# A change to a kernel

A Trainium2 kernel in raw Bass. Each change is traced through the code before it is run; then its result is given, and at the end why.

## The inputs

The reference program's inputs, by name, type and shape:

~~~text
x: float32 [32, 128, 256]
ctx_1024: float32 [32, 128, 256]
condB_tau: float32 [32]
fside_BxS2_0: float32 [32, 128]
condB_pt: float32 [32]
_lenS2: int32 [32]
L0_xcond_Wq: float32 [256, 256]
L0_xcond_bq: float32 [256]
L0_xcond_Wk: float32 [256, 256]
L0_xcond_bk: float32 [256]
L0_xcond_Wv: float32 [256, 256]
L0_xcond_bv: float32 [256]
L0_xcond_Wo: float32 [256, 256]
L0_xcond_bo: float32 [256]
L0_ffn_gate: float32 [256, 8]
L0_ffn_W1: float32 [8, 256, 1024]
L0_ffn_b1: float32 [8, 1024]
L0_ffn_W2: float32 [8, 1024, 256]
L0_ffn_b2: float32 [8, 256]
L0_ffn_Ws1: float32 [256, 1024]
L0_ffn_bs1: float32 [1024]
L0_ffn_Ws2: float32 [1024, 256]
L0_ffn_bs2: float32 [256]
L1_xcond_Wq: float32 [256, 256]
L1_xcond_bq: float32 [256]
L1_xcond_Wk: float32 [256, 256]
L1_xcond_bk: float32 [256]
L1_xcond_Wv: float32 [256, 256]
L1_xcond_bv: float32 [256]
L1_xcond_Wo: float32 [256, 256]
L1_xcond_bo: float32 [256]
L1_ffn_w_gate: float32 [1024, 256]
L1_ffn_w_up: float32 [1024, 256]
L1_ffn_w_down: float32 [256, 1024]
L2_xcond_W_a: float32 [256, 256]
L2_xcond_W_c: float32 [256, 512]
L2_ffn_bn_gamma: float32 [256]
L2_ffn_bn_beta: float32 [256]
L2_ffn_w_q: float32 [2048, 256]
L2_ffn_keys_p: float32 [8, 64, 2, 128]
L2_ffn_down: float32 [16384, 256]
L2_ffn_up: float32 [16384, 256]
L3_xcond_Wq: float32 [256, 256]
L3_xcond_bq: float32 [256]
L3_xcond_Wk: float32 [256, 256]
L3_xcond_bk: float32 [256]
L3_xcond_Wv: float32 [256, 256]
L3_xcond_bv: float32 [256]
L3_xcond_Wo: float32 [256, 256]
L3_xcond_bo: float32 [256]
L3_ffn_gate_w: float32 [8, 256]
L3_ffn_expert_w: float32 [8, 256, 256]
~~~

## The kernel

This version passes the check below. Parts that the changes do not touch are left out, as marked.

~~~python
from contextlib import ExitStack
import concourse.bass as bass
from concourse import mybir
ALU = mybir.AluOpType
ACT = mybir.ActivationFunctionType
F32 = mybir.dt.float32
BF16 = mybir.dt.bfloat16
F16 = mybir.dt.float16
I32 = mybir.dt.int32
U32 = mybir.dt.uint32
AX_X = mybir.AxisListType.X
P = 128
TILES = 32
D = 256
KC = D // P
# ... lines 16 to 18 left out
G = 4
GT = G * P
GROUPS = TILES // G
# ... lines 22 to 82 left out
def at_start(t, n):
    return isinstance(t, int) and t < n
# ... lines 85 to 92 left out
def is_last(g):
    return isinstance(g, int) and g == GROUPS - 1
def attention(nc, keep, tag, w, ctxT, following, load_first=False, integers=None):
    with ExitStack() as ctx:
# ... lines 97 to 134 left out
        ps_m = bank("m")
# ... lines 136 to 141 left out
        k_full, k_taken, k_ready = sem("k_full"), sem("k_taken"), sem("k_ready")
        xn_ready, xt_full, xt_taken = sem("xn_ready"), sem("xt_full"), sem("xt_taken")
        q_full, q_taken = sem("q_full"), sem("q_taken")
        v_full, v_taken = sem("v_full"), sem("v_taken")
        s_full, max_ready, p_ready = sem("s_full"), sem("max_ready"), sem("p_ready")
        t_full, t_taken = sem("t_full"), sem("t_taken")
        o_full, den_ready, o_taken = sem("o_full"), sem("den_ready"), sem("o_taken")
        y_full, y_taken, tmp_ready, x_ready = sem("y_full"), sem("y_taken"), sem("tmp_ready"), sem("x_ready")
        row_link = sem("row_link")
        ctx_v = ctxT.rearrange("(k p) n -> p k n", p=P)
        block = ctx.enter_context(nc.Block())
        @block.sync
        def _(sp):
            def load(g):
                s = g % 2
                sp.dma_start(ctx_t[:, s, :, :], ctx_v[:, :, g * GT:(g + 1) * GT]).then_inc(ctx_loaded[s], 16)
                sp.dma_start(tau[:, s, :], keep["tau"][:, g * GT:(g + 1) * GT]).then_inc(ctx_loaded[s], 16)
                sp.dma_start(delta[:, s, :], keep["delta"][:, g * GT:(g + 1) * GT]).then_inc(ctx_loaded[s], 16)
            load(0)
            if load_first:
                w.load(sp)
            load(1)
            following.load(sp)
            for g in range(2, GROUPS):
                sp.wait_ge(v_full, 2 * (g - 2) + 2)
                sp.wait_ge(k_ready, KC * (g - 2) + KC)
                sp.wait_ge(delta_ready, g - 1)
                load(g)
        @block.scalar
        def _(act):
            def keys(g, c, src):
                n = g * KC + c
                act.wait_ge(k_full, n + 1)
                if not at_start(n, 2):
                    act.wait_ge(k_ready, n - 1)
                act.activation(kraw[:, c % 2, :], src, ACT.Identity, bias=bk[:, c:c + 1]).then_inc(k_taken, 1)
            def norm(g):
                for u in range(G):
                    t = g * G + u
                    ins = act.activation(xn[:, u:u + 1, :], X[:, t:t + 1, :], ACT.Identity,
                                         scale=rstd[:, t:t + 1], bias=nmr[:, t:t + 1])
                ins.then_inc(xn_ready, 1)
            def columns(g, n, src):
                act.wait_ge(xt_full, g * 2 + n + 1)
                act.activation(xnT[:, :, n * 256:(n + 1) * 256], src.rearrange("p (k n) -> p k n", k=KC),
                               ACT.Copy).then_inc(xt_taken, 1)
            def queries(g, s, c, src):
                act.wait_ge(q_full, g * KC + c + 1)
                for e in range(2):
                    ins = act.activation(qT[:, s, e, c, :], src, ACT.Identity, scale=marks[:, e:e + 1],
                                         bias=bq4[:, e, c:c + 1])
                ins.then_inc(q_taken, 1)
            def values(g, s, n, src):
                act.wait_ge(v_full, g * 2 + n + 1)
                pairs = v[:, s, n * HEADS:(n + 1) * HEADS, :].rearrange("p a (b e) -> p a b e", b=3)
                act.activation(pairs[:, :, 0:3:2, :], src.rearrange("p (a b e) -> p a b e", b=2, e=DK),
                               ACT.Copy).then_inc(v_taken, 1)
            def exps(t, j):
                act.wait_ge(t_full, t * 4 + j + 1)
                act.activation(pT[:, 4 * j:4 * j + 4, :], ps_t[j % 2][:, :].rearrange("p (h n) -> p h n", h=4),
                               ACT.Exp).then_inc(t_taken, 1)
            def outputs(t, parity):
                act.wait_ge(y_full, t + 1)
                if not at_start(t, 2):
                    act.wait_ge(x_ready, t - 1)
                act.activation(y[:, parity, :], ps_m[:, 0:D], ACT.Copy).then_inc(y_taken, 1)
            def group(g, s):
                more = not is_last(g)
# ... lines 210 to 238 stand in the diff
                        integers.rounded(act, 2 * (t - ROUND_FROM))
                        integers.rounded(act, 2 * (t - ROUND_FROM) + 1)
            act.activation(rstd[:, :], MV[:, :, 1], ACT.Sqrt, bias=keep["eps"][:, 0:1]).then_inc(rstd_sq, 1)
            w.wait(act)
            for c in range(KC):
                keys(0, c, s_banks[c])
            act.wait_ge(norm_ready, 1)
            norm(0)
            values(0, 0, 0, ps_o[:, :])
            values(0, 0, 1, ps_m[:, :])
            for n in range(2):
                columns(0, n, ps_t[n][:, :])
# ... lines 251 to 256 stand in the diff
        @block.gpsimd
        def _(pool):
            def split(g, s):
                link = Tally(delta_link, g, 5)
                if not at_start(g, 1):
                    pool.wait_ge(delta_ready, g)
                pool.wait_ge(ctx_loaded[s], (g - s) * 24 + 48)
                for n, part in enumerate((delta[:, s, :], rest[:, :])):
                    link.inc(pool.tensor_copy(piece[:, n, :], part))
                    pool.wait_ge(link.sem, link.base + link.n)
                    link.inc(pool.tensor_tensor(piece[:, 2 + n, :], piece[:, n, :],
                                                marks[:, 2 + n:3 + n].broadcast_to([P, GT]), ALU.mult))
                    pool.wait_ge(link.sem, link.base + link.n)
                    ins = pool.tensor_tensor(rest[:, :] if n == 0 else delta3[:, s, :], part, piece[:, 2 + n, :], ALU.add)
                    if n == 0:
                        link.inc(ins)
                        pool.wait_ge(link.sem, link.base + link.n)
                ins.then_inc(delta_ready, 1)
                link.close()
            def keys(g, s, c):
                pool.wait_ge(k_taken, g * KC + c + 1)
                pool.tensor_tensor(kT[:, s, c, :], kraw[:, c % 2, :], tau[:, s, :], ALU.mult).then_inc(k_ready, 1)
            def rows(t, parity):
                x = X[:, t:t + 1, :]
                if not at_start(t, 2):
                    pool.wait_ge(x_ready, t - 1)
                pool.tensor_tensor(tmp[:, parity:parity + 1, :], x,
                                   bo2[:, :].rearrange("p (a n) -> p a n", a=1), ALU.add).then_inc(tmp_ready, 1)
                pool.wait_ge(tmp_ready, t + 1)
                pool.wait_ge(y_taken, t + 1)
                pool.tensor_tensor(x, y[:, parity, :].rearrange("p (a n) -> p a n", a=1),
                                   tmp[:, parity:parity + 1, :], ALU.add).then_inc(x_ready, 1)
            def group(g, s):
# ... lines 290 to 301 stand in the diff
            for c in range(KC):
                keys(0, 0, c)
            pool.wait_ge(bo_taken, 1)
            groups(pool, group)
            for t in (TILES - 2, TILES - 1):
                rows(t, t % 2)
        @block.tensor
        def _(pe):
            def keys(g, s, c, dst):
                if c == 0:
                    pe.wait_ge(ctx_loaded[s], (g - s) * 24 + 48)
                for k in range(KC):
                    ins = pe.matmul(dst, wk[:, k, c * P:(c + 1) * P], ctx_t[:, s, k, :], start=(k == 0),
                                    stop=(k == KC - 1))
                ins.then_inc(k_full, 1)
            def columns(g, n, dst):
                pe.wait_ge(xn_ready, g + 1)
                for u in (2 * n, 2 * n + 1):
                    for k in range(KC):
                        at = k * 256 + (u % 2) * P
                        ins = pe.transpose(dst[:, at:at + P], xn[:, u, k * P:(k + 1) * P], ident[:, :])
                ins.then_inc(xt_full, 1)
            def queries(g, c, dst):
                pe.wait_ge(xt_taken, g * 2 + 2)
                for k in range(KC):
                    ins = pe.matmul(dst, wq[:, k, c * P:(c + 1) * P], xnT[:, k, :], start=(k == 0),
                                    stop=(k == KC - 1))
                ins.then_inc(q_full, 1)
            def values(s, n, dst):
                for u in range(2):
                    at = (2 * n + u) * P
                    for k in range(KC):
                        ins = pe.matmul(dst[:, u * D:(u + 1) * D], ctx_t[:, s, k, at:at + P], wv[:, k, :],
                                        start=(k == 0), stop=(k == KC - 1))
                ins.then_inc(v_full, 1)
            def scores(g, s, u):
                t = g * G + u
                if not at_start(t, 1):
                    pe.wait_ge(p_ready, t * 2)
                if u == 0:
                    pe.wait_ge(delta_ready, g + 1)
                    pe.wait_ge(q_taken, g * KC + KC)
                    pe.wait_ge(k_ready, g * KC + KC)
                at = slice(u * P, (u + 1) * P)
                for r in range(4):
                    row = slice(32 * r, 32 * r + 3)
                    each = delta3[row, s, at].rearrange("p (a n) -> p a n", a=1).broadcast_to([3, 4, P])
                    pe.matmul(ps_s[:, r, :, :], ones_h[row, :], each, start=True, stop=False, skip_group_check=True)
                for c in range(KC):
                    for e in range(2):
                        for r in range(4):
                            row = slice(32 * r, 32 * r + 32)
                            ins = pe.matmul(ps_s[:, r, 2 * c + e, :], qT[row, s, e, c, at], kT[row, s, c, at],
                                            start=False, stop=True, skip_group_check=True)
                ins.then_inc(s_full, 1)
            def turn_probs(t, parity, j):
                pe.wait_ge(p_ready, t * 2 + j // 2 + 1)
                if not (at_start(t, 1) and j < 2):
                    pe.wait_ge(t_taken, t * 4 + j - 1)
                for c in range(4):
                    ins = pe.transpose(ps_t[j % 2][:, c * P:(c + 1) * P], probs[:, parity, j, c, :], ident[:, :])
                ins.then_inc(t_full, 1)
            def weighted_values(g, s, u, j):
                t = g * G + u
                if j == 0:
                    if not at_start(t, 1):
                        pe.wait_ge(o_taken, t)
                    if u == 0:
                        pe.wait_ge(v_taken, g * 2 + 2)
                pe.wait_ge(t_taken, t * 4 + j + 1)
                at, half = j // 2 * P, j % 2 * DK
                for c in range(4):
                    pair = u * HEADS // 2 + 4 * (j // 2) + c
                    pe.matmul(ps_o[32 * c:32 * c + 32, at:at + P], v[:, s, pair, half:half + 32], pT[:, 4 * j + c, :],
                              start=(j == 0), stop=(j % 2 == 1), skip_group_check=True)
                for c in range(4):
                    ins = pe.matmul(ps_o[32 * c:32 * c + 32, D + at:D + at + P], ones[:, half:half + 32],
                                    pT[:, 4 * j + c, :], start=False, stop=(j % 2 == 1), skip_group_check=True)
                if j == 3:
                    ins.then_inc(o_full, 1)
            def output_rows(t, parity):
                pe.wait_ge(o_taken, t + 1)
# ... lines 384 to 452 stand in the diff
            pe.wait_ge(bvw_ready, 2)
            for k in range(KC):
                ins = pe.matmul(ps_m[:, 0:D], bvw[:, k, :], wo[:, k, :], start=(k == 0), stop=(k == KC - 1))
            ins.then_inc(bo_full, 1)
            values(0, 0, ps_o[:, :])
            pe.wait_ge(bo_taken, 1)
            values(0, 1, ps_m[:, :])
            for n in range(2):
                columns(0, n, ps_t[n][:, :])
            for c in range(KC):
                queries(0, c, s_banks[2 + c])
            pe.wait_ge(zero_ready, 4)
            scores(0, 0, 0)
            groups(pe, group)
            for t in (TILES - 2, TILES - 1):
                pe.wait_ge(y_taken, t)
                output_rows(t, t % 2)
        @block.vector
        def _(dve):
            def softmax(t, parity):
                dve.wait_ge(s_full, t + 1)
                halves = [ps_s[:, :, 2 * n:2 * n + 2, :] for n in range(2)]
                maxima = [mx[:, 8 * n:8 * n + 8].rearrange("p (r c) -> p r c", c=2) for n in range(2)]
                for n in range(2):
                    dve.tensor_reduce(maxima[n], halves[n], AX_X, ALU.max).then_inc(max_ready, 1)
                if not at_start(t, 2):
                    dve.wait_ge(t_full, t * 4 - 4)
                for n in range(2):
                    dve.wait_ge(max_ready, t * 2 + n + 1)
                    dve.tensor_tensor(probs[:, parity, 2 * n:2 * n + 2, :, :].rearrange("p c r n -> p r c n"), halves[n],
                                      mx[:, 8 * n:8 * n + 8].rearrange("p (r c a) -> p r c a", c=2, a=1).broadcast_to(
                                          [P, 4, 2, P]), ALU.subtract).then_inc(p_ready, 1)
            def divide(t, parity):
                dve.wait_ge(o_full, t + 1)
                dve.reciprocal(rden[:, :], ps_o[:, D:2 * D]).then_inc(den_ready, 1)
                if not at_start(t, 2):
                    dve.wait_ge(y_full, t - 1)
                dve.wait_ge(den_ready, t + 1)
                dve.tensor_tensor(oT[:, parity, :, :], ps_o[:, 0:D].rearrange("p (k n) -> p k n", k=KC),
                                  rden[:, :].rearrange("p (k n) -> p k n", k=KC), ALU.mult).then_inc(o_taken, 1)
            def row_stats(t):
                link = Tally(row_link, t, 2)
                dve.wait_ge(x_ready, t + 1)
                finish_rows(dve, keep, link, t, bst)
                link.close()
            def group(g, s):
                for u in range(G):
# ... lines 500 to 509 stand in the diff
                        integers.limited(dve, (t - ROUND_FROM - 5) // 4)
            dve.memset(v[:, :, :, DK:2 * DK], 0.0).then_inc(zero_ready, 1)
            ones_v = ones[:, :].rearrange("p (a b) -> p a b", a=3)
            dve.memset(ones_v[:, 1, :], 0.0).then_inc(zero_ready, 1)
            dve.memset(ones_v[:, 0:3:2, :], 1.0).then_inc(zero_ready, 1)
            dve.memset(ones_h[:, :], 1.0 / DK ** 0.5).then_inc(zero_ready, 1)
            w.wait(dve)
            for k in range(KC):
                dve.tensor_scalar(bvw[:, k, :], ident[:, :], 0.0, bv[:, k:k + 1], ALU.mult, ALU.add).then_inc(bvw_ready, 1)
            for e in range(2):
                ins = dve.tensor_scalar(bq4[:, e, :], bq[:, :], marks[:, e:e + 1], None, ALU.mult)
            ins.then_inc(bias_ready, 1)
            dve.wait_ge(rstd_sq, 1)
            dve.reciprocal(rstd[:, :], rstd[:, :]).then_inc(rstd_ready, 1)
            dve.wait_ge(rstd_ready, 1)
            dve.scalar_tensor_tensor(nmr[:, :], MV[:, :, 0], -1.0, rstd[:, :], ALU.mult, ALU.mult).then_inc(norm_ready, 1)
            dve.wait_ge(bo_full, 1)
            dve.tensor_tensor(bo2[:, :], ps_m[:, 0:D], bo[:, :], ALU.add).then_inc(bo_taken, 1)
            softmax(0, 0)
            groups(dve, group)
            divide(TILES - 1, (TILES - 1) % 2)
            for t in (TILES - 2, TILES - 1):
                row_stats(t)
INNER = 1024
ROUND = 12582912.0
TOTALS_AT = 4 * G + 1
ROUND_FROM = TOTALS_AT + 1
class BitWeights:
    names = ("gate", "up", "down")
    def __init__(self, nc, keep, w):
        self.stack = ExitStack()
        self.w = w
        self.raw = [w.at[n] for n in self.names]
        def sb(name, shape, dt=F32):
            return self.stack.enter_context(nc.sbuf_tensor(f"bq_{name}", shape, dt, side="right"))
        self.wb = {n: sb(n, [P, KC * INNER], BF16) for n in self.names}
        self.sized = sb("sized", [P, KC * INNER])
        self.ones = sb("ones", [P, P])
        self.asum = sb("asum", [P, 3])
        self.wmean = sb("wmean", [P, 4])
        self.wscale = sb("wscale", [P, 3])
        self.shift = sb("shift", [P, 2])
        self.consts, self.sums_ready, self.summed = (
            keep["semaphore"]("bq_consts"), keep["semaphore"]("bq_sums_ready"), keep["semaphore"]("bq_summed"))
        self.mean_link, self.scales_ready = keep["semaphore"]("bq_mean_link"), keep["semaphore"]("bq_scales_ready")
        self.shifted, self.whole, self.clipped = (
            keep["semaphore"]("bq_shifted"), keep["semaphore"]("bq_whole"), keep["semaphore"]("bq_clipped"))
    def constants(self, pool):
        pool.memset(self.ones[:, :], 1.0).then_inc(self.consts, 1)
        pool.memset(self.wmean[:, :], 0.0).then_inc(self.consts, 1)
        pool.memset(self.shift[:, 0:1], ROUND).then_inc(self.consts, 1)
        pool.memset(self.shift[:, 1:2], -ROUND).then_inc(self.consts, 1)
    def magnitudes(self, act, n):
        if n == 0:
            self.w.wait(act)
        else:
            act.wait_ge(self.sums_ready, n)
        act.activation(self.sized[:, :], self.raw[n][:, :], ACT.Abs,
                       accum_out=self.asum[:, n:n + 1]).then_inc(self.sums_ready, 1)
    def totals(self, pe, dst):
        pe.wait_ge(self.consts, 4)
        pe.wait_ge(self.sums_ready, 3)
        pe.matmul(dst, self.ones[:, :], self.asum[:, :], start=True, stop=True,
                  skip_group_check=True).then_inc(self.summed, 1)
    def scales(self, dve, src):
        dve.wait_ge(self.consts, 4)
        dve.wait_ge(self.summed, 1)
        dve.tensor_scalar(self.wmean[:, 0:3], src, 1.0 / (D * INNER), 1e-5, ALU.mult, ALU.max).then_inc(
            self.mean_link, 1)
        dve.wait_ge(self.mean_link, 1)
# ... lines 580 to 612 left out
def shared_ffn(nc, keep, w, probs, idx, row_dram, sum_dram, load_held, following):
# ... lines 614 to 618 left out
    with ExitStack() as ctx:
# ... lines 620 to 635 left out
        before = sb("before", [P, P])
# ... lines 637 to 730 left out
        def _(act):
            layer_norm_scale(act, None, keep, rstd, rstd_sq, rstd_done)
            w.wait(act)
            def columns(g):
                for i in range(2):
                    first.wait_full(act, g, f"xt{i}")
                    at = g * GT + i * 256
                    first.take(act.activation(xnT[:, :, at:at + 256],
                                              first.bank(f"xt{i}")[:, :].rearrange("p (k n) -> p k n", k=KC),
                                              ACT.Copy), f"xt{i}")
            columns(0)
            for g in range(GROUPS):
                for c in range(HCH):
# ... lines 744 to 746 left out
                    if g == 0 and c < GROUPS - 1:
                        columns(c + 1)
# ... lines 749 to 752 left out
        def _(pe):
# ... lines 754 to 756 left out
            def columns(g):
                for i in range(2):
                    first.claim(pe, g, f"xt{i}")
                    for u in (2 * i, 2 * i + 1):
                        pe.wait_ge(xn_ready, g * G + u + 1)
                        for k in range(KC):
                            at = k * 256 + (u % 2) * P
                            ins = pe.transpose(first.bank(f"xt{i}")[:, at:at + P], row[:, g % 2, u, k * P:(k + 1) * P],
                                               ident[:, :])
                    first.filled(ins)
# ... lines 767 to 797 left out
            columns(0)
            for i in range(2):
                first.wait_taken(pe, 0, f"xt{i}")
            for g in range(GROUPS):
                for c in range(HCH):
# ... lines 803 to 807 left out
                    if g == 0:
                        if c < GROUPS - 1:
                            columns(c + 1)
# ... lines 811 to 830 left out
        def _(dve):
            layer_norm_scale(None, dve, keep, rstd, rstd_sq, rstd_done)
            w.wait(dve)
            def norm(g):
                if g >= 2:
                    dve.wait_ge(row_stored[g % 2], g // 2 * 16)
                    first.wait_full(dve, g - 2, "xt1")
                for u in range(G):
                    t = g * G + u
                    dve.tensor_scalar(row[:, g % 2, u, :], X[:, t, :], MV[:, t, 0:1], rstd[:, t:t + 1], ALU.subtract,
                                      ALU.mult).then_inc(xn_ready, 1)
# ... lines 842 to 975 left out
            for g in range(GROUPS):
                norm(g)
# ... lines 978 to 998 left out
def routed_ffn(nc, keep, w, held, idx, row_dram, sum_dram):
    tag = "ro"
    with ExitStack() as ctx:
# ... lines 1002 to 1063 left out
        def _(act):
            def columns(e):
                for n in range(2):
                    first.wait_full(act, e, f"xt{n}")
                    first.take(act.activation(xnT[:, :, n * 256:(n + 1) * 256],
                                              first.bank(f"xt{n}")[:, :].rearrange("p (k n) -> p k n", k=KC),
                                              ACT.Copy), f"xt{n}")
            def turn(i, last):
                for s in range(2):
# ... lines 1073 to 1078 left out
                    if not (last and s == 1):
                        columns(e + 1)
            columns(0)
# ... lines 1082 to 1084 left out
        def _(pe):
            for r in (first, main):
                r.start_empty(pe)
            def columns(e, s, arrived):
                pe.wait_ge(gathered[s], arrived)
                for n in range(2):
                    first.claim(pe, e, f"xt{n}")
                    for u in (2 * n, 2 * n + 1):
                        for k in range(KC):
                            at = k * 256 + (u % 2) * P
                            ins = pe.transpose(first.bank(f"xt{n}")[:, at:at + P],
                                               row[:, s, u, k * P:(k + 1) * P], ident[:, :])
                    first.filled(ins)
            def turn(i, last):
                for s in range(2):
# ... lines 1100 to 1109 left out
                    for u in range(SLOTS):
# ... lines 1111 to 1117 left out
                        if u == 1 and not (last and s == 1):
                            columns(e + 1, 1 - s, (i + s + 1) * 16 * SLOTS)
            columns(0, 0, 16 * SLOTS)
# ... lines 1121 to 1153 left out
def bit_ffn(nc, keep, integers, following):
    tag = "bf"
    with ExitStack() as ctx:
# ... lines 1157 to 1161 left out
        wmean = integers.wmean
        wg = integers.wb["gate"][:, :].rearrange("p (k n) -> p k n", k=KC)
        wu = integers.wb["up"][:, :].rearrange("p (k n) -> p k n", k=KC)
        wd = integers.wb["down"][:, :].rearrange("p (k n) -> p k n", k=INNER // P)
        shift = integers.shift
# ... lines 1167 to 1192 left out
        def _(act):
            def norm(t):
                act.activation(xn[:, t % 2, :], X[:, t, :], ACT.Identity, scale=rstd[:, t:t + 1],
                               bias=nmr[:, t:t + 1]).then_inc(xn_ready, 1)
# ... lines 1197 to 1217 left out
            norm(0)
            norm(1)
# ... lines 1220 to 1222 left out
            norm(2)
            for t in range(TILES):
# ... lines 1225 to 1229 left out
                if t + 3 < TILES:
                    norm(t + 3)
                h_columns(t)
        @block.tensor
        def _(pe):
# ... lines 1235 to 1268 left out
            pe.wait_ge(integers.clipped, 3)
# ... lines 1270 to 1281 left out
        def _(dve):
# ... lines 1283 to 1323 left out
            for t in range(TILES):
                s, more = t % 2, t + 2 < TILES
# ... lines 1326 to 1335 left out
                if more:
# ... lines 1337 to 1350 left out
                if more:
# ... lines 1352 to 1361 left out
def windowed_attention(nc, keep, w, ctxT, following):
    tag = "wa"
    with ExitStack() as ctx:
# ... lines 1365 to 1417 left out
        def _(act):
# ... lines 1419 to 1430 left out
            def columns(g):
                if g >= 2:
                    ys.wait_full(act, g - 2, "y1")
                for n in range(2):
                    xt.wait_full(act, g, f"xt{n}")
                    xt.take(act.activation(xnT[:, g % 2, :, n * 256:(n + 1) * 256],
                                           xt.bank(f"xt{n}")[:, :].rearrange("p (k n) -> p k n", k=KC),
                                           ACT.Copy), f"xt{n}")
# ... lines 1439 to 1447 left out
            def exps(g):
                act.wait_ge(mx_ready, g + 1)
                for u in range(G):
                    act.activation(sc[:, u, :], sc[:, u, :], ACT.Exp, bias=mx[:, u:u + 1],
                                   accum_out=den[:, u:u + 1]).then_inc(exp_ready, 1)
# ... lines 1453 to 1462 left out
            columns(0)
# ... lines 1464 to 1466 left out
            exps(0)
            products(1)
            columns(1)
            distances(1)
            for g in range(GROUPS):
                turned_weights(g)
                if g + 1 < GROUPS:
                    exps(g + 1)
                tanhs(g)
                if g + 2 < GROUPS:
                    products(g + 2)
                    columns(g + 2)
                    distances(g + 2)
        @block.tensor
        def _(pe):
# ... lines 1482 to 1500 left out
            def columns(g):
                for n in range(2):
                    xt.claim(pe, g, f"xt{n}")
                    for u in (2 * n, 2 * n + 1):
                        pe.wait_ge(xn_ready, g * G + u + 1)
                        for k in range(KC):
                            at = k * 256 + (u % 2) * P
                            ins = pe.transpose(xt.bank(f"xt{n}")[:, at:at + P], xn[:, u, k * P:(k + 1) * P],
                                               ident[:, :])
                    xt.filled(ins)
# ... lines 1511 to 1543 left out
            columns(0)
            scores(0)
            products(1)
            columns(1)
            for g in range(GROUPS):
# ... lines 1549 to 1552 left out
                if g + 2 < GROUPS:
                    products(g + 2)
                    columns(g + 2)
        @block.vector
        def _(dve):
            def norm(g):
                if g >= 1:
                    xt.wait_full(dve, g - 1, "xt1")
                for u in range(G):
                    t = g * G + u
                    dve.tensor_scalar(xn[:, u:u + 1, :], X[:, t:t + 1, :], MV[:, t, 0:1],
                                      rstd[:, t:t + 1], ALU.subtract, ALU.mult).then_inc(xn_ready, 1)
# ... lines 1565 to 1612 left out
            norm(0)
# ... lines 1614 to 1622 left out
            norm(1)
# ... lines 1624 to 1626 left out
            for g in range(GROUPS):
                if g + 2 < GROUPS:
                    norm(g + 2)
# ... lines 1630 to 1637 left out
PK_HEADS = 8
PK_KEYS = 64
# ... lines 1640 to 1649 left out
PAIRS = TILES // 2
UNITS = ECH // 2
def product_key_experts(nc, keep, w, experts_w, x_dram):
    tag = "pk"
    with ExitStack() as ctx:
# ... lines 1655 to 1698 left out
        keys = act_h[:, 1, 2 * PK_HEADS:2 * PK_HEADS + 4, :].rearrange("p a (b c) -> p (a b) c", c=PK_KEYS)
# ... lines 1700 to 1730 left out
        def _(sp):
            for g in range(GROUPS):
# ... lines 1733 to 1735 left out
                if g == 1:
                    for dst, src in ((wq, w["wq"]), (keys, w["keys"]), (gamma[:, :], w["gamma"]),
# ... lines 1738 to 1767 left out
        def _(act):
# ... lines 1769 to 1772 left out
            def norm(t):
                for k in range(KC):
                    ins = act.activation(xb[:, t % 2, k, :], XT[:, t // 2, k, t % 2 * P:(t % 2 + 1) * P], ACT.Identity,
                                         scale=bn[:, k, 0:1], bias=bn[:, k, 1:2])
                ins.then_inc(xb_ready, 1)
            def columns(g):
                act.wait_ge(x_stored[g], 16)
                for n in range(2):
                    at = g * G + 2 * n
                    xt.wait_full(act, g, f"xt{n}")
                    xt.take(act.activation(X[:, at:at + 2, :].rearrange("p a n -> p (a n)"), xt.bank(f"xt{n}")[:, :],
                                           ACT.Copy), f"xt{n}")
            layer_norm_scale(act, None, keep, rstd, rstd_sq, None)
            for g in range(GROUPS):
                columns(g)
# ... lines 1788 to 1796 left out
            norm(0)
            for c in range(GROUPS - 1, UNITS):
                hidden(0, c)
            for t in range(TILES):
                p, s = t // 2, t % 2
                if t + 1 < TILES:
                    norm(t + 1)
# ... lines 1804 to 1813 left out
        def _(pe):
            for r in (sims, cols, tail, hid, wts, xt):
                r.start_empty(pe)
            def columns(g):
                for n in range(2):
                    xt.claim(pe, g, f"xt{n}")
                    for u in (2 * n, 2 * n + 1):
                        pe.wait_ge(xn_ready, g * G + u + 1)
                        for k in range(KC):
                            at = k * D + (u % 2) * P
                            ins = pe.transpose(xt.bank(f"xt{n}")[:, at:at + P], xn[:, u, k * P:(k + 1) * P],
                                               ident[:, :])
                    xt.filled(ins)
            def fold(k, half):
                if k == 0 and half == 0:
                    pe.wait_ge(w_loaded, 64)
                for c in range(half * PK_HEADS, (half + 1) * PK_HEADS):
                    at = (c % PK_HEADS) * PK_KEYS
                    ins = pe.matmul(ps_w[2 * k + half][:, at:at + PK_KEYS], wq[:, c, k * P:(k + 1) * P],
                                    keys[:, c, :], start=True, stop=True)
# ... lines 1834 to 1864 left out
            def tile(t):
                p, s = t // 2, t % 2
                more, ahead = t + 1 < TILES, p + 1 < PAIRS
                if more:
# ... lines 1869 to 1891 left out
                for c in range(ECH):
                    if more and c == PICKED_AT:
# ... lines 1894 to 1898 left out
            for g in range(GROUPS):
                columns(g)
# ... lines 1901 to 1914 left out
        def _(dve):
            PICK_LINKS, ROW_LINKS = 14, 2
            def norm(g):
                for u in range(G):
                    t = g * G + u
                    if g:
                        xt.wait_full(dve, g - 1, f"xt{u // 2}")
                    dve.tensor_scalar(xn[:, u, :], X[:, t, :], MV[:, t, 0:1], rstd[:, t:t + 1], ALU.subtract,
                                      ALU.mult).then_inc(xn_ready, 1)
# ... lines 1924 to 2014 left out
            def experts(t, s, more):
                dve.wait_ge(sigs_ready, t + 1)
                for b in range(HOT_BUFS - 1):
                    spread(t, b)
                    if b == 1 and not at_start(t, 1):
                        read_sums(t - 1)
                for b in range(NB):
# ... lines 2022 to 2026 left out
                    if more and b == 0:
# ... lines 2028 to 2040 left out
            def turn(i, last):
                for s in range(2):
                    t = i * 2 + s
                    more = not (last and s == 1)
                    experts(t, s, more)
                    if more:
                        picks(t + 1)
                    if not at_start(t, 1):
                        finish(t - 1)
            layer_norm_scale(None, dve, keep, rstd, rstd_sq, setup)
            for g in range(GROUPS):
                norm(g)
# ... lines 2053 to 2077 left out
def top2_experts(nc, keep, w, out):
    tag = "mo"
    with ExitStack() as ctx:
# ... lines 2081 to 2129 left out
        def _(act):
# ... lines 2131 to 2138 left out
            def turn(g, s, more):
                if more:
# ... lines 2141 to 2145 left out
        def _(pe):
# ... lines 2147 to 2149 left out
            def columns(g):
                for n in range(2):
                    first.claim(pe, g, f"xt{n}")
                    for u in (2 * n, 2 * n + 1):
                        pe.wait_ge(xn_ready, g * G + u + 1)
                        for k in range(KC):
                            at = k * 256 + (u % 2) * P
                            ins = pe.transpose(first.bank(f"xt{n}")[:, at:at + P], xn[:, u, k * P:(k + 1) * P],
                                               ident[:, :])
                    first.filled(ins)
# ... lines 2160 to 2170 left out
            def turn(g, s, more):
                for u in range(G):
                    if u == 1 and more:
                        columns(g + 1)
                    if u == 2 and more:
# ... lines 2176 to 2183 left out
            columns(0)
# ... lines 2185 to 2187 left out
        def _(dve):
# ... lines 2189 to 2191 left out
            def norm(g):
                if not (isinstance(g, int) and g == 0):
                    first.wait_full(dve, g - 1, "xt1")
                for u in range(G):
                    t = g * G + u
                    dve.tensor_scalar(xn[:, u:u + 1, :], X[:, t:t + 1, :], MV[:, t, 0:1],
                                      rstd[:, t:t + 1], ALU.subtract, ALU.mult).then_inc(xn_ready, 1)
# ... lines 2199 to 2237 left out
            def turn(g, s, more):
                link = Tally(sum_link, g, 4 * G)
                if more:
                    norm(g + 1)
                dve.wait_ge(stored, g * 16 + 16)
                for u in range(G):
                    t = g * G + u
                    if u == 2 and more:
# ... lines 2246 to 2262 left out
            norm(0)
            weights(0, 0)
            turns(dve, turn)
def build(nc, a, out):
    with ExitStack() as ctx:
# ... lines 2268 to 2348 left out
        integers = BitWeights(nc, keep, bit_w)
        attention(nc, keep, "a1", att_w, a["ctxT"], bit_w, integers=integers)
# ... lines 2351 to 2354 left out
        bit_ffn(nc, keep, integers, win_w)
        integers.free()
# ... lines 2357 to 2364 left out
        product_key_experts(nc, keep, {
            "wq": a["L2_w_q"].rearrange("(c p) n -> p c n", p=P), "keys": a["L2_keys"], "gamma": a["L2_gamma"],
# ... lines 2367 to 2429 left out
~~~

## The check

Each version is built for the chip and then run in the instruction-level simulator with its race detector on. The run must end, and the outputs must be finite and agree with the reference within bounds. A version can fail by a data race, a semaphore race, a deadlock, NaN or inf, wrong values, a read of memory that it has not written, or a refusal by the build. The simulator fills memory that was never written with NaN and refuses most reads of bytes that still belong to an earlier tile. The race detector takes semaphore waits and drains, with what follows from them, as order. Queue order serves between TensorE's matmuls and transposes, except in the row-tile case below; on another engine it does not order a compute instruction's write after an earlier compute instruction's read, whatever the distance. It also counts as data races, when nothing orders them, two engines on one PSUM bank and 32-partition quadrant, reads included; two matmuls from different row tiles of one tiling mode into one bank and quadrant; and two Pool instructions in which different Q7 cores both read or both write the same 16 partitions, the cores being counted from each operand's start partition. A wait on an engine's compute instruction covers its earlier compute instructions. Most reads of SBUF or PSUM bytes last written under another tensor's name are refused, padding included.

## Change 1, to the kernel above

~~~diff
--- before.py
+++ after.py
@@ -210,29 +210,28 @@
                 m = ps_m[:, :]
                 for u in range(G):
                     t = g * G + u
+                    if more and u == 0:
+                        columns(g + 1, 0, m)
+                    if more and u in (1, 2):
+                        keys(g + 1, u - 1, m)
+                    if more and u == 3:
+                        values(g + 1, 1 - s, 0, m)
+                    if more and t == 0:
+                        columns(g + 1, 1, m)
+                    exps(t, 0)
+                    exps(t, 1)
                     if not at_start(t, 2):
                         outputs(t - 2, u % 2)
-                    exps(t, 0)
-                    exps(t, 1)
-                    if more and u == 0:
-                        keys(g + 1, 0, m)
-                    if more and u == 1:
-                        columns(g + 1, 0, m)
-                    if more and u == 2:
-                        queries(g + 1, 1 - s, 0, m)
-                    if more and u == 3:
-                        values(g + 1, 1 - s, 0, m)
                     exps(t, 2)
                     exps(t, 3)
-                    if more and u == 0:
-                        keys(g + 1, 1, m)
-                        norm(g + 1)
-                    if more and u == 1:
+                    if more and u == 0 and t:
                         columns(g + 1, 1, m)
-                    if more and u == 2:
-                        queries(g + 1, 1 - s, 1, m)
+                    if more and u in (1, 2):
+                        queries(g + 1, 1 - s, u - 1, m)
                     if more and u == 3:
                         values(g + 1, 1 - s, 1, m)
+                        if g + 2 < GROUPS:
+                            norm(g + 2)
                     if integers and g == 3 and u < 3:
                         integers.magnitudes(act, u)
                     if integers and 0 <= t - ROUND_FROM < 12:
@@ -251,6 +250,7 @@
             act.wait_ge(bias_ready, 1)
             for c in range(KC):
                 queries(0, 0, c, s_banks[2 + c])
+            norm(1)
             groups(act, group)
             for t in (TILES - 2, TILES - 1):
                 outputs(t, t % 2)
@@ -290,12 +290,12 @@
                 more = not is_last(g)
                 for u in range(G):
                     t = g * G + u
+                    if more and u in (1, 2):
+                        keys(g + 1, 1 - s, u - 1)
                     if not at_start(t, 2):
                         rows(t - 2, u % 2)
                     if more and u == 0:
-                        keys(g + 1, 1 - s, 0)
                         split(g + 1, 1 - s)
-                        keys(g + 1, 1 - s, 1)
             if integers:
                 integers.constants(pool)
             split(0, 0)
@@ -384,69 +384,72 @@
                 for k in range(KC):
                     ins = pe.matmul(ps_m[:, 0:D], oT[:, parity, k, :], wo[:, k, :], start=(k == 0), stop=(k == KC - 1))
                 ins.then_inc(y_full, 1)
-            def m_after_y(t):
+            def first_filler(g, s, u, m):
+                if u == 0:
+                    pe.wait_ge(v_taken, g * 2 + 2)
+                    columns(g + 1, 0, m)
+                elif u == 1:
+                    pe.wait_ge(xt_taken, g * 2 + 4)
+                    keys(g + 1, 1 - s, 0, m)
+                elif u == 2:
+                    pe.wait_ge(q_taken, g * KC + KC + 1)
+                    keys(g + 1, 1 - s, 1, m)
+                else:
+                    pe.wait_ge(q_taken, g * KC + 2 * KC)
+                    values(1 - s, 0, m)
+            def after_first_filler(g, u):
+                if u == 0:
+                    pe.wait_ge(xt_taken, g * 2 + 3)
+                elif u == 3:
+                    pe.wait_ge(v_taken, g * 2 + 3)
+                else:
+                    pe.wait_ge(k_taken, g * KC + KC + u)
+            def second_filler(g, s, u, m):
+                t = g * G + u
                 if at_start(t, 2):
-                    pe.wait_ge(v_taken, 2)
-                    if t == 1:
-                        pe.wait_ge(k_taken, 2 * KC)
+                    after_first_filler(g, u)
                 else:
                     pe.wait_ge(y_taken, t - 1)
+                if u == 0:
+                    columns(g + 1, 1, m)
+                elif u == 3:
+                    values(1 - s, 1, m)
+                else:
+                    queries(g + 1, u - 1, m)
             def group(g, s):
                 more = not is_last(g)
                 m = ps_m[:, :]
                 for u in range(G):
                     t = g * G + u
-                    if not at_start(t, 2):
-                        if u == 0:
-                            pe.wait_ge(v_taken, g * 2 + 2)
-                        elif not more:
-                            pe.wait_ge(y_taken, t - 2)
-                        elif u == 1:
-                            pe.wait_ge(k_taken, g * KC + 2 * KC)
-                        elif u == 2:
-                            pe.wait_ge(xt_taken, g * 2 + 4)
-                        else:
-                            pe.wait_ge(q_taken, g * KC + 2 * KC)
-                        output_rows(t - 2, u % 2)
+                    if t == 0:
+                        first_filler(g, s, u, m)
+                        second_filler(g, s, u, m)
                     if u < G - 1:
                         scores(g, s, u + 1)
                     elif more:
                         scores(g + 1, 1 - s, 0)
-                    if integers and t == TOTALS_AT:
-                        m_after_y(t)
-                        integers.totals(pe, ps_m[:, D:D + 3])
+                    if more and t:
+                        first_filler(g, s, u, m)
                     turn_probs(t, u % 2, 0)
                     turn_probs(t, u % 2, 1)
-                    if integers and t == TOTALS_AT:
-                        pe.wait_ge(integers.mean_link, 1)
-                    if more:
-                        m_after_y(t)
-                        if u == 0:
-                            keys(g + 1, 1 - s, 0, m)
-                        elif u == 1:
-                            columns(g + 1, 0, m)
-                        elif u == 2:
-                            queries(g + 1, 0, m)
+                    if not at_start(t, 2):
+                        if more:
+                            after_first_filler(g, u)
+                        elif u == 0:
+                            pe.wait_ge(v_taken, g * 2 + 2)
                         else:
-                            values(1 - s, 0, m)
+                            pe.wait_ge(y_taken, t - 2)
+                        output_rows(t - 2, u % 2)
                     turn_probs(t, u % 2, 2)
                     turn_probs(t, u % 2, 3)
-                    weighted_values(g, s, u, 0)
-                    weighted_values(g, s, u, 1)
-                    if more and u == 0:
-                        pe.wait_ge(k_taken, g * KC + KC + 1)
-                        keys(g + 1, 1 - s, 1, m)
-                    if more and u == 1:
-                        pe.wait_ge(xt_taken, g * 2 + 3)
-                        columns(g + 1, 1, m)
-                    if more and u == 2:
-                        pe.wait_ge(q_taken, g * KC + KC + 1)
-                        queries(g + 1, 1, m)
-                    if more and u == 3:
-                        pe.wait_ge(v_taken, g * 2 + 3)
-                        values(1 - s, 1, m)
-                    weighted_values(g, s, u, 2)
-                    weighted_values(g, s, u, 3)
+                    if integers and t == TOTALS_AT:
+                        pe.wait_ge(y_taken, t - 1)
+                        integers.totals(pe, ps_m[:, D:D + 3])
+                        pe.wait_ge(integers.mean_link, 1)
+                    if more and t:
+                        second_filler(g, s, u, m)
+                    for j in range(4):
+                        weighted_values(g, s, u, j)
             w.wait(pe)
             for c in range(KC):
                 keys(0, 0, c, s_banks[c])
@@ -500,10 +503,10 @@
                     t = g * G + u
                     if not at_start(t, 1):
                         divide(t - 1, (u + 1) % 2)
+                    if not (is_last(g) and u == G - 1):
+                        softmax(t + 1, (u + 1) % 2)
                     if integers and t == TOTALS_AT:
                         integers.scales(dve, ps_m[:, D:D + 3])
-                    if not (is_last(g) and u == G - 1):
-                        softmax(t + 1, (u + 1) % 2)
                     if not at_start(t, 2):
                         row_stats(t - 2)
                     if integers and t >= ROUND_FROM + 5 and (t - ROUND_FROM - 5) % 4 == 0:
~~~

### Trace

1. Hunks in order.
- ACT `group`: reorders the readers of `ps_m` (`columns`, `keys`, `values`, `queries`, `outputs`). `norm` moves from `norm(g + 1)` at u=0 to `norm(g + 2)` at u=3. Touches `xn`, `xnT`, `kraw`, `qT`, `v`, `y`.
- ACT prologue: adds `norm(1)` after `queries(0, 0, c, ...)`. Touches `xn`, `xn_ready`.
- Pool `group`: `keys(g + 1, 1 - s, u - 1)` at u=1,2, ahead of `rows`. Touches `kT`, `kraw`, `tau`, `k_ready`.
- PE `group`: `first_filler`, `after_first_filler`, `second_filler` replace `m_after_y`; `output_rows` and `totals` move. Touches `ps_m`, `ps_o`, `ps_s`, `ps_t`.
- DVE `group`: `integers.scales` moves after `softmax(t + 1)`.

2. Order on `ps_m`, PE against ACT, at t=0. PE: waits `v_taken` 2 (prologue `values(0, 0, 1, ps_m)` read), `columns(1, 0)`, then `after_first_filler` waits `xt_taken` 3, `columns(1, 1)`. ACT: `columns(1, 0)` needs `xt_full` 3, `columns(1, 1)` needs 4, both before `exps(0, 0)`. The prologue gave two increments of each, so the values fit.

3. t=1. PE: `xt_taken` 4, `keys(1, 1, 0)` (`k_full` 3); `second_filler` with `at_start(1, 2)` waits `k_taken` 0+2+1=3, then `queries(1, 0)`. ACT: `keys(1, 0)` gives `k_taken` 3, `queries(1, 1, 0)` gives `q_taken` 3. t=2. PE: `q_taken` 3, `keys(1, 1, 1)`, `k_taken` 4, `output_rows(0)`, `y_taken` 1, `queries(1, 1)`. t=3: `q_taken` 4, `values(1, 0)`, `v_taken` 3, `output_rows(1)`, `y_taken` 2, `values(1, 1)`. t=4 (g=1, u=0): `v_taken` 4, `columns(2, 0)`, `xt_taken` 5, `output_rows(2)`, `y_taken` 3, `columns(2, 1)`. t=5: `xt_taken` 6. Every write to `ps_m` waits for the reader of the one before, in ACT's order.

4. Last group, g=7. t=28 waits `v_taken` 16, reached by `values(7, 1, 1)` at t=27. t=29 waits `y_taken` 27, from `outputs(26)` at t=28. The tail waits `y_taken` t. Closed.

5. `totals` at t=17 (g=4, u=1). PE waits `y_taken` 16, from `outputs(15)`, which follows ACT `keys(5, 0)`. It writes `ps_m[:, 256:259]`, then waits `mean_link` 1 before `queries(5, 0)`. Does DVE reach `scales`? DVE at t=17 runs `divide(16)` (`o_full` 17, from t=16), `softmax(18)` (`s_full` 19, `t_full` 68), then `scales`. PE issues `scores` of tile 18 and all four `turn_probs(17)` (`t_full` up to 72) before `totals`. No cycle, and the bank is not read by ACT meanwhile.

6. `xn`, single buffer. `norm(1)` overwrites what PE `columns(0, n)` transposes read; ACT waited `xt_full` 2 in the prologue, which covers both. `norm(g + 2)` at u=3 follows ACT's wait for `xt_full` 2g+4 at u=0. `xn_ready` reaches g+2 in order, matching `pe.wait_ge(xn_ready, g + 1)`. Closed.

7. `X` tiles in `norm(g + 2)`: read at u=3 of group g; Pool `rows` writes them after `y_taken` t+1, an ACT increment later than the `norm`. The earlier read only widens the gap.

8. `xnT`, single buffer. ACT `columns(g + 1, 0)` overwrites what PE `queries(g, c)` read. It waits `xt_full` 2g+3, a PE instruction later than those matmuls, and a wait on an engine's compute instruction covers its earlier compute instructions. For g=0 the prologue queries precede too. PE `queries(g + 1)` waits `xt_taken` 2g+4. Closed.

9. `qT[:, 1 - s]` at u=1: last readers are `scores` of group g-1, the last issued at tile 4g-2, before `q_full`. `kT[:, 1 - s]` on Pool: `k_taken` follows `k_full`, later than those scores. `v[:, 1 - s]` at u=3 is written after `v_full`, later than `weighted_values` of g-1. `kraw` keeps `act.wait_ge(k_ready, n - 1)`: n=2 needs 1, n=4 needs 3 (Pool at t=1).

10. `tau[:, 1 - s]` read by Pool `keys`: `split(g + 1)` at u=0 waits `ctx_loaded[1 - s]` before both `keys` calls, and PE `keys` with c=0 waits as well. `values(1 - s, 0)` at u=3 reads `ctx_t` after that PE wait at u=1. SP `load(g)` waits `v_full` 2(g-2)+2, covering the earlier `keys`. For `load(2)`: `v_full` 2, `k_ready` 2, `delta_ready` 1, all prologue. `load(g + 1)` needs only counts from group g-1. No cycle.

11. Pool progress. At t=1 `keys(1, 1, 0)` needs `k_taken` 3, ACT's first step of t=1. At t=2 `keys(1, 1, 1)`, then `rows(0)` needs `y_taken` 1. ACT `outputs(t - 2)` waits `x_ready` t-3, from `rows(t - 4)` two tiles back. `scores(g + 1, 0)` at u=3 needs `k_ready` 2g+4 (Pool u=2), `q_taken` 2g+4 (ACT u=2, after PE's u=2 `second_filler`), `delta_ready` g+2. All come earlier.

12. PE against ACT inside a tile. PE `turn_probs(t, 2)` waits `t_taken` 4t+1, from `exps(t, 0)`. ACT `outputs(t - 2)` stands before `exps(t, 2)` and needs `y_full` t-1; PE issues `output_rows` before `turn_probs(t, 2)`. `output_rows(t - 2)` needs `o_taken` t-1, from `divide(t - 2)` at DVE tile t-1. `first_filler` stands after `scores(t + 1)`, which waits `p_ready` 2t+2 from `softmax(t)`, run at DVE tile t-1. `turn_probs(t, 0)` waits `t_taken` 4t-1. No cycle.

13. `pT`: `exps(t, j)` overwrites what `weighted_values(t - 1, j)` read. It waits `t_full` 4t+j+1, and all four `weighted_values(t - 1)` precede `turn_probs(t, 0)` on PE. Closed.

14. `oT` and `ps_o`. `divide(t)` waits `y_full` t-1, from `output_rows(t - 2)`, issued in PE tile t before `weighted_values(t)`. `weighted_values(t, 0)` waits `o_taken` t; `divide(t - 1)` needs `y_full` t-2 from tile t-1. For t=0 it waits `v_taken` 2, covering ACT's prologue read of `ps_o`.

15. Row tiles. `scores` writes `ps_s[:, r]` by row tile, unchanged. At t=0 `scores(0, 0, 1)` waits `p_ready` 2. `ps_t` first use in `turn_probs(0, 0)` has no `t_taken` wait; the prologue `queries` waited `xt_taken` 2, covering ACT's reads of `ps_t`.

16. Prologue `norm(1)` on ACT needs `norm_ready`, waited before `norm(0)`. Prologue PE `scores(0, 0, 0)` needs `q_taken` 2, issued before `norm(1)`. `norm(0)` and `norm(1)` write the same `xn` on one engine, ordered through `xn_ready` 1, PE `columns(0)`, `xt_full`. ACT writes to `y[:, parity]` keep their `x_ready` wait.

17. Build. `t == 0`, `and t` and `g + 2 < GROUPS` need g as a Python integer, or an expression that permits them. The body of `groups` is left out. The printed, unchanged lines `g == 3`, `0 <= t - ROUND_FROM < 12` and `t == TOTALS_AT` branch on concrete values with `integers` set; the other `attention` call, if any, is also left out. Operands and engines are unchanged; no space is added.

18. Weighing. No printed access lacks an order and no wait cycle appears. The riskiest new accesses are `norm(g + 2)` on the single `xn`, closed by `act.wait_ge(xt_full, g * 2 + n + 1)` at u=0, and `totals` on `ps_m`, closed by `pe.wait_ge(y_taken, t - 1)` and `mean_link`. The forecast is a pass.

Verdict before the run: it passes the check (chance of passing: 80 in 100).

### Result

The version passed the check. It also gave the right result on a Trainium2 chip.

## Why change 1 passed

A near version failed with a data race:

~~~text
PsumBankConflict: PSUM bank conflict (core 0): Activation READ(a1_ps_m) and the earlier PE WRITE(a1_ps_m) both use PSUM bank 7, partitions 0-31, and nothing orders them: the earlier instruction is PE instruction #5039 and engine Activation is only synchronized with PE instructions through #5038.
Prior Instruction I-10656 :  PE Matmult wait:S[bq_sums_ready]>=3 out=[dt.float32@a1_ps_m_set+256:[[512, 128], [1, 3]]] in=[dt.float32@bq_asum_set:[[3, 128], [1, 3]], dt.float32@bq_ones_set:[[128, 128], [1, 128]]] start_tensor_calc=True stop_tensor_calc=True tile_size=(128, 128) tile_position=(0, 0)  update:S[bq_summed]++1
[cut]
~~~

From that version to this one:

~~~diff
--- before.py
+++ after.py
@@ -441,9 +441,9 @@
                             pe.wait_ge(y_taken, t - 2)
                         output_rows(t - 2, u % 2)
-                    if integers and t == TOTALS_AT:
-                        integers.totals(pe, ps_m[:, D:D + 3])
                     turn_probs(t, u % 2, 2)
                     turn_probs(t, u % 2, 3)
                     if integers and t == TOTALS_AT:
+                        pe.wait_ge(y_taken, t - 1)
+                        integers.totals(pe, ps_m[:, D:D + 3])
                         pe.wait_ge(integers.mean_link, 1)
                     if more and t:
~~~

The weak place is `integers.totals(pe, ps_m[:, D:D + 3])` at t = `TOTALS_AT` = 17. It writes columns 256 to 258 of the bank whose columns `0:D` ACT reads in `outputs(15)`.

The deciding rule is in the Trainium skill, "PSUM — Partial Sum Buffer": two engines on one bank and 32-partition quadrant collide even on disjoint columns. The message applies the same rule.

The near version issued `totals` directly after `output_rows(t - 2, u % 2)`, with no wait on `y_taken`. ACT's `act.wait_ge(y_full, t + 1)` covers PE only up to the last matmul of `output_rows`. That fits the message: ACT is synchronized through #5038, and the write is #5039, I-10656, `a1_ps_m_set+256`, updating `bq_summed`. The printed part of the message does not name the ACT instruction. By the code it is the copy in `outputs(15)`: PE waited `k_taken` for the read in `keys(5, 0)`, and ACT's next read of `ps_m` waits on `q_full`, raised after `totals`.

This version puts `pe.wait_ge(y_taken, t - 1)` before `totals`. The value 16 comes from that copy, so the read has ended. Then `pe.wait_ge(integers.mean_link, 1)` holds `queries(5, 0)` until DVE has read the totals, and ACT's next read of `ps_m` waits on `q_full`. Before the change, `m_after_y(t)` gave the same `y_taken` wait.

The near version on a chip: not run. By that page a collision raises an error and can return wrong data.

The trace in hindsight. Step 5 decided it: it placed `totals` behind `y_taken` 16 from `outputs(15)`, and `queries(5, 0)` behind `mean_link`. Step 18 named that access and that line among the riskiest, and the near version failed where the wait is missing.

Step 6 is loose in one count: g+2 is the value of `xn_ready` that `columns(g + 1)` waits for in group g, given by `norm(g + 1)`. The `norm(g + 2)` named just before it brings the count to g+3, the wait in `columns(g + 2)`, so the closure stands.

Step 17 rested on left-out lines, the body of `groups` and any other `attention` call. The pass settles that `t == 0`, `and t` and `g + 2 < GROUPS` build.

To carry over. When a matmul that writes spare columns of a shared PSUM bank is moved in raw Bass, check that it waits for the other engine's pending read of that bank and quadrant, even where the columns are disjoint. A reader's wait on the previous matmul does not order the one issued after it.
